# A change to a kernel

A Trainium2 kernel in raw Bass. Each change is traced through the code before it is run; then its result is given, and at the end why.

## The kernel

This version passes the check below. Parts that the changes do not touch are left out, as marked.

~~~python
import concourse.bass as bass
from concourse import mybir
from contextlib import ExitStack
F32 = mybir.dt.float32
# ... lines 5 to 11 stand in the diff
AX = mybir.AxisListType
N = 1875
E = 60000
D = 256
P = 128
# ... lines 17 to 22 left out
R2 = 2
# ... lines 24 to 26 left out
WIN = 16
WINS = -(-N // WIN)
NW = WINS * WIN
STEPS = E // P + WINS
SH = NT
KW = WIN * SH
# ... lines 33 to 35 left out
Q = 4 * P
FW = D + H
PG = 4
NG = P // PG
OPG = PG // 2 + 1
AU = 32
AS = 8
A_N = (STEPS - AS) // AU
TABS_AT = 10
NFS = 8
SC = -(-STEPS // P)
SFULL = SC - 1
GTAIL = -(-(STEPS - SFULL * P) // PG)
KOW = PG * SC * P
assert SFULL * P <= 512 and PG * P <= 512 and PG * SC * 3 * H <= 512
GB = 7
NGB = TILES // GB
assert NGB * GB == TILES and NGB % 2 == 1
NSLOT = 3
GA = 4
NPL, NPB = 2 * NSLOT, 2 * NGB
def part_tiles(m):
    lo = GB * (m // 2) + GA * (m % 2)
    return lo, lo + (GB - GA if m % 2 else GA)
def part_landed(m):
    lo, hi = part_tiles(m)
    return 16 * (hi - lo) * (m // NPL + 1)
GC_UP, GC_DOWN = 5, 4
GC_ER, GC_ET = GC_UP * (NG - 1) // GC_DOWN, SC
LINE = 4
# ... lines 66 to 73 stand in the diff
RG = 8
RGRP = -(-RSTEPS // RG)
RB8 = 8
ORING = 3
assert NT <= RRING - RB and RRING % RB == 0 and RG == 2 * RB
GROUPS = [(t, min(t + 4, NT)) for t in range(0, NT, 4)]
CW = NW // 4
CN = 3 * P
NC = NP // CN
STRIDE = -(-STEPS // LINE) * LINE
A_SLO, A_KEY, A_DJ, A_IDX, A_WS, A_WI, A_IOT = (STRIDE * i for i in range(7))
# ... lines 85 to 92 left out
A_IE = A_DG
A_RING = A_BIG
A_KO = A_RING + 2 * GB * FW
A_OHT = A_KO + 2048
A_ERW = A_OHT + 2048
# ... lines 98 to 104 stand in the diff
A_BA = A_S + H * Q
A_FA = A_ERS
A_CIN, A_CRF, A_CRB = A_SLO, A_WS, A_WS + Q
A_FL = A_DJ
A_NF, A_NL, A_NB = A_SEL + GB * FW, A_F, A_ERS + P * SC * H
assert A_S >= A_RING + 2 * GB * FW
G_EARLY = GR - 1
B_EARLY = next(m + 1 for m in range(NPB) if part_tiles(m)[1] >= G_EARLY * P)
# ... lines 113 to 115 left out
A_AL = A_SUM
A_HB = A_AL + H * Q
assert A_SK + 2 * AU <= A_ERS and GB * FW <= GR * STEPS
assert A_TB % LINE == 0 and A_OR + ORING * RG * P <= A_TB and RSTEPS <= Q
# ... lines 120 to 124 left out
A_WT = A_CH + 2 * NW
A_REM = A_WT + 12 * D
A_BI = A_REM + D
A_END = A_BI + 4 * D
# ... lines 129 to 131 left out
assert A_FB >= A_HB + D and A_OR >= A_X + NT * D
assert A_CNT + NW <= A_CH and A_B1 + R2 * NT * MW <= A_WT and A_B1 + 12 * CN <= A_CNT
SPAN = (2048 + 1 - (P - 1)) // P - 1
assert A_FS + NFS * 2 * FW <= A_END and A_BA + H * Q <= A_FA and A_FA + H * Q <= A_NB and A_NB + Q <= A_END and A_NF + Q <= A_NL and A_CRB + Q <= A_X + (NT - 1) * D and A_CH + 14 * D <= A_WT and A_CIN + 2 * Q <= A_FL and A_FL + 2 * Q <= A_WS and A_ERS + P * SC * H <= A_END and A_KO + 3 * KOW // 2 <= A_ERW
def build(nc, rec, x, xT, edge0, w0, a0l, a0r, cols, hrow, wrel, brow, wih, w1, w2, w3, b3, wp1, bp1, wl1, bl1, wr1, wp2, bp2, wl2, bl2, wr2,
          wt3, a3l, a3r, out):
    ctx = ExitStack()
    with ctx:
        sb = lambda n, s, d: ctx.enter_context(nc.sbuf_tensor(n, s, d))
# ... lines 141 to 145 left out
        sorted_t = nc.dram_tensor("sorted_records", (EP, 4), I32).ap()
        al_t = nc.dram_tensor("al_table", (NP, H), F32).ap()
        AR = sb("arena", [P, A_END], F32)
        ADJ = sb("adjacency", [P, R2, NW * SH], U16)
        ident = sb("ident", [P, P], F32)
        ones = sb("ones", [P, P], F32)
# ... lines 152 to 154 left out
        iota480 = sb("iota480", [P, R2 * KW], F16)
# ... lines 156 to 158 left out
        cnt = sb("cnt", [P, 4], F32)
        GI = sb("gather_idx", [P, 2, GB], I32)
        TCOL = sb("step_tile", [P, SC], F32)
# ... lines 162 to 166 left out
        E3 = sb("edge_ends", [P, 2, NT], I32)
        S3 = sb("scores3", [P, 3, NT * H], F32)
        SC16 = sb("edge_cols", [P, 2, H * GR], F32)
        SCOL = sb("step_times_128", [P, SC], F32)
        NXT = sb("next_tile", [P, GR, 4], I32)
        FLG = sb("unsorted_flag", [P, 1], I32)
        FLF = sb("unsorted_count", [P, 3], F32)
# ... lines 174 to 179 stand in the diff
                n *= d
            v = AR[:, off:off + n]
            if len(dims) == 2:
                v = v.rearrange("p (a b) -> p a b", b=dims[1])
            elif len(dims) == 3:
                v = v.rearrange("p (a b c) -> p a b c", b=dims[1], c=dims[2])
            return v
        EARLY = ADJ[:, :, :].rearrange("p r k -> p (r k)").bitcast(F32)
        RL = EARLY[:, 0:4 * Q].bitcast(I32)
        RLv = RL.rearrange("p (n f) -> p n f", f=4)
        LI = EARLY[:, 4 * Q:5 * Q].bitcast(I32)
        LJ = EARLY[:, 5 * Q:6 * Q].bitcast(I32)
        IDm = EARLY[:, 7 * Q:8 * Q]
        AT = EARLY[:, 8 * Q:8 * Q + 4 * Q * 2].rearrange("p (a n) -> p a n", a=2)
        TMP = EARLY[:, 16 * Q:20 * Q]
        VL = EARLY[:, 20 * Q:20 * Q + 128].rearrange("p (k n) -> p k n", k=2)
        ELS = EARLY[:, 21 * Q:21 * Q + NT * 64].rearrange("p (t n) -> p t n", n=64)
        SB0 = 24 * Q
        DT = EARLY[:, SB0:SB0 + Q]
        DLO, DHI = EARLY[:, SB0 + Q:SB0 + 2 * Q], EARLY[:, SB0 + 2 * Q:SB0 + 3 * Q]
        RT = EARLY[:, SB0 + 3 * Q:SB0 + 7 * Q].bitcast(I32)
        LD = EARLY[:, SB0 + 7 * Q:SB0 + 8 * Q]
        OL, OLT, DGc, TRI, TRIT, JNK = (EARLY[:, SB0 + 8 * Q + P * j:SB0 + 8 * Q + P * (j + 1)] for j in range(6))
        JNK4 = EARLY[:, SB0 + 11 * Q:SB0 + 12 * Q]
        HI16 = EARLY[:, SB0 + 10 * Q:SB0 + 10 * Q + 16]
        CUR = EARLY[:, SB0 + 10 * Q + 16:SB0 + 10 * Q + 32]
        TOT = EARLY[:, SB0 + 10 * Q + 32:SB0 + 10 * Q + 48]
        RNK = EARLY[:, SB0 + 10 * Q + 48:SB0 + 10 * Q + 52]
        POS = EARLY[:, SB0 + 10 * Q + 52:SB0 + 10 * Q + 53].bitcast(I32)
        RS4 = EARLY[:, SB0 + 10 * Q + 56:SB0 + 10 * Q + 60].bitcast(I32)
        NTL = GR * P
        CMR = EARLY[:, SB0:SB0 + Q].bitcast(F16)[:, 0:RSTEPS]
        WSR = EARLY[:, SB0 + Q:SB0 + Q + RSTEPS]
        IDR = EARLY[:, SB0 + 2 * Q:SB0 + 2 * Q + RSTEPS]
        IDI = EARLY[:, SB0 + 3 * Q:SB0 + 3 * Q + RSTEPS].bitcast(I32)
        SELR = EARLY[:, 53 * Q:53 * Q + GR * RSTEPS // 2].bitcast(F16).rearrange("p (g s) -> p g s", g=GR)
# ... lines 216 to 224 stand in the diff
        SUM = ar(A_SUM, Q, H)
        AL = ar(A_AL, Q, H)
# ... lines 227 to 232 stand in the diff
        KEY16 = EARLY[:, 47 * Q:47 * Q + SC * P // 2].bitcast(F16).rearrange("p (c e) -> p c e", e=P)
        OFFP = EARLY[:, 45 * Q + 8:45 * Q + 8 + P * SC].bitcast(I32)
        ERF = EARLY[:, 48 * Q:48 * Q + WINS * H].rearrange("p (w h) -> p w h", h=H)
# ... lines 236 to 242 stand in the diff
        IE = ar(A_IE, Q).bitcast(I32)
        SLOT = [ar(o, GB, FW) for o in (A_RING, A_RING + GB * FW, A_SEL)]
        PLACE = [SLOT[k // 2][:, GA:GB, :] if k % 2 else SLOT[k // 2][:, 0:GA, :] for k in range(NPL)]
        KO = [AR[:, A_KO + k * KOW // 2:A_KO + (k + 1) * KOW // 2].bitcast(F16) for k in range(3)]
        ERW = AR[:, A_ERW:A_ERS].bitcast(BF16)
        ERWv = ERW.rearrange("p (w q h) -> p w q h", q=3, h=H)
        ERS, ERSf = AR[:, A_ERS:A_ERS + P * SC * H].rearrange("p (a c h) -> p a c h", c=SC, h=H), ar(A_ERS, P * SC * H)
        ET, SELT = ar(A_ET, 2, 4 * P), ar(A_SELT, 2, 4 * P)
        S, FA, BA = ar(A_S, H, Q), ar(A_FA, H, Q), ar(A_BA, H, Q)
# ... lines 252 to 254 left out
        UNR = EARLY[0:H, 43 * Q:44 * Q]
        FB, FBf = ar(A_FB, RRING, FW), ar(A_FB, RRING * FW)
        SK = ar(A_SK, 2, AU)
# ... lines 258 to 260 left out
        MT = [AR[:, A_B1 + MW * i:A_B1 + MW * (i + 1)] for i in range(R2 * NT)]
        CNTS = ar(A_CNT, NW)
        def parts(i):
            return [MT[i].bitcast(BF16)[:, D * q:D * (q + 1)] for q in range(3)]
        WIDE = [AR[:, A_B1 + D * i:A_B1 + D * (i + 1)] for i in range(R2 * NT)]
        def chunk(at, k, wide):
            if wide:
                return AR[:, at[1] + k * NW:at[1] + (k + 1) * NW]
            return AR[:, at[0] + k * NW // 2:at[0] + (k + 1) * NW // 2].bitcast(F16)
        REM = ar(A_REM, D)
        CH1, CH2 = (A_XT + 2 * NP - NW, A_B1 + R2 * NT * D), (A_CH, A_CH)
        CNTX = ar(A_XT, NW)
# ... lines 273 to 277 left out
        CH = ar(A_CH, 2, NW)
        HC = [ar(A_WT + 1024 + k * 2 * CN, 2, CN) for k in range(2)]
        WREL = ar(A_WT, 2 * R2, D).rearrange("p (k r) n -> p k r n", k=2)
# ... lines 281 to 286 left out
        BROW = [ar(A_BI, 4 * D), ar(A_CH + 10 * D, 4 * D)]
        BPF = [AR[:, A_BI + 2 * D * j:A_BI + 2 * D * (j + 1)].bitcast(BF16) for j in range(2)]
        BP, BP2 = (f.rearrange("p (b n) -> p b n", n=D) for f in BPF)
        BSPLIT = [[AR[:, o + 2 * D * j:o + 2 * D * (j + 1)].bitcast(BF16) for j in range(3)] + [AR[:, o + 6 * D:o + (10 - k) * D]]
                  for k, o in ((1, A_WT + 1024), (0, A_CH))]
# ... lines 292 to 298 stand in the diff
            agg_evd gate_mm gate_ev c_ready tc_ready hn_ready x1_mm x1_ev x2_mm x2_ev x3_mm x3_add ld_b2 ld_wt2 ld_wt3
            p_mm p_ev hi_ready cnt_red cnt_mm big_mm o_mm o_ready nrm_done h_ready pool_gate vl3_done t_mm t_ev t_st key_mm
            key_ev er_st er_ld erw_ready kc_ev oht er_mm er_red et_mm et_ev selt sc_mm flag_cmp flag_mm
            flag_ready srt_oh srt_hist srt_add srt_pre srt_a srt_b srt_c srt_d srt_e srt_put srt_link
            srt_in srt_t srt_tv ld_sorted s3_ready s3_exp out_st dve_link""".split()
        s = {n: sem(n) for n in names}
        g_done = [sem(f"scores_gathered{i}") for i in range(NPL)]
        row_dma = [sem(f"row_buffer_moved{i}") for i in range(NRB)]
        fs_all = [16 * len(range(k, 4 * NT, NFS)) for k in range(NFS)]
# ... lines 308 to 314 stand in the diff
                skip_runtime_bounds_check_because="window and tile numbers of the walk stay in range for any sorted edges")[1]
        def kc_total(n):
            return PG // 2 * n + min(n, GTAIL)
        def xt_bank(n, q):
# ... lines 319 to 321 left out
        def _(sp):
# ... lines 323 to 333 left out
            unsorted = sp.value_load(FLG[0:1, 0:1], min_val=0, max_val=EP)
# ... lines 335 to 341 left out
            for i in range(NT * 4):
                if i == 0:
                    store_scores()
                sp.wait_ge(s["feat_ev"], i + 1)
# ... lines 346 to 349 left out
            for m in range(NPB):
                k = m % NPL
                lo, hi = part_tiles(m)
                sp.wait_ge(g_done[k], part_landed(m))
# ... lines 354 to 359 stand in the diff
                    sp.dma_start(WREL[:, :, r, :], wrel[r, :, :].rearrange("(k p) n -> p k n", k=2)).then_inc(s["ld_wt1"], 16)
# ... lines 361 to 367 stand in the diff
            for b in range(RBLK):
                t0, t1 = RB * b, min(RB * (b + 1), TILES)
                if b == 0:
                    sp.wait_ge(s["collected"], NPB)
                if b == (A_S - A_FB) // (RB * FW):
                    sp.wait_ge(s["als_mm"], H)
                if b >= NRB:
                    k = (b - NRB) % RB8
                    if k == 0:
                        n = min(RB8, RBLK - b)
                        freed = nc.values_load_multi_w_load_instructions(
                            REL[:, b - NRB:b - NRB + n], engines=[SP], min_val=RB, max_val=RSTEPS)[1]
# ... lines 380 to 385 left out
            sp.wait_ge(s["m_ev"], 3 * R2 * NC)
# ... lines 387 to 391 left out
            sp.wait_ge(s["chunk_used"], R2 * SH)
# ... lines 393 to 413 left out
        def _(pool):
            g = nc.gpsimd
            g.memset(ident[:, :], 0.0).then_inc(s["pool_link"], 1)
            g.memset(ones[:, :], 1.0)
            g.memset(ones16[:, :], 1.0)
            pool.wait_ge(s["pool_link"], 1)
            g.affine_select(out=ident[:, :], in_=ident[:, :], compare_op=ALU.not_equal, fill=1.0, base=0,
# ... lines 421 to 426 left out
            g.iota(iota480[:, :], pattern=[[1, R2 * KW]], base=0, channel_multiplier=0, allow_small_or_imprecise_dtypes=True)
# ... lines 428 to 433 left out
            unsorted = pool.value_load(FLG[0:1, 0:1], min_val=0, max_val=EP)
            with pool.If(unsorted >= 1):
# ... lines 436 to 442 left out
                with pool.Fori(0, NTL) as i:
                    pool.wait_ge(s["srt_e"], i + 1)
                    pool.sem_inc(s["pool_gate"], 1)
                    g.indirect_dma_start(out=sorted_t, out_offset=bass.IndirectOffsetOnAxis(ap=POS, axis=0),
# ... lines 447 to 451 left out
            pool.dma_start(ERF, er_t[0:NW * R8, :].rearrange("(w c) h -> c w h", c=P)).then_inc(s["er_ld"], 16)
# ... lines 453 to 456 left out
            pool.wait_ge(s["sel_free"], 1)
            for m in range(NPB):
                k = m % NPL
                if m >= NPL:
                    pool.wait_ge(row_dma[k], fs_all[k] + 16 * (m // NPL))
                    pool.wait_ge(s["collected"], m - NPL + 1)
                lo, hi = part_tiles(m)
                for t in range(lo, hi):
                    g.indirect_dma_start(out=PLACE[k][:, t - lo, :], out_offset=None, in_=feat_t,
                                         in_offset=bass.IndirectOffsetOnAxis(ap=IE[:, t:t + 1], axis=0))\
# ... lines 467 to 469 left out
            for t in range(NT):
                g.indirect_dma_start(out=AG3[:, t, :], out_offset=None, in_=al_t,
                                     in_offset=bass.IndirectOffsetOnAxis(ap=E3[:, 0, t:t + 1], axis=0)).then_inc(g3[t // 4], 16)
                g.indirect_dma_start(out=G3[:, t, :], out_offset=None, in_=xt_t,
                                     in_offset=bass.IndirectOffsetOnAxis(ap=E3[:, 1, t:t + 1], axis=0)).then_inc(g3[t // 4], 16)
        @block.scalar
        def _(act):
            a = nc.scalar
            def row_scores(i):
                c, k = i % 4, i % NFS
                a.activation(FS[:, k, :, D:FW], ELS[:, i // 4, 8 * c:8 * c + 8].rearrange("p (r h) -> p r h", h=H), ACT.Copy).then_inc(s["tab_st"], 1)
            for i in range(NT * 4):
# ... lines 482 to 488 left out
                a.activation(FS[:, i % NFS, :, 0:D], PS[i % 4][:, :].rearrange("p (r d) -> p r d", d=D), ACT.Copy).then_inc(s["feat_ev"], 1)
                if i >= NFS:
                    row_scores(i)
            def collect(m):
# ... lines 493 to 503 stand in the diff
            act.wait_ge(s["er_st"], 16)
            act.wait_ge(s["erw_ready"], 1)
            for g in range(NG):
                if g >= 3:
                    act.wait_ge(s["er_mm"], g - 2)
                for j in range(PG // 2, PG):
                    act.wait_ge(s["kb_mm"], PG * g + j + 1)
                    a.activation(KO[g % 3][:, 512 * j:512 * j + SFULL * P], PS[j][:, 0:SFULL * P], ACT.Copy).then_inc(s["kc_ev"], 1)
# ... lines 512 to 518 stand in the diff
            for c in range(SC):
                act.wait_ge(s["et_mm"], c + 1)
                if c >= 2:
# ... lines 522 to 547 stand in the diff
                if g == G_EARLY:
                    for b in range(max(got, B_EARLY), NPB):
                        collect(b)
                act.wait_ge(s["lane_mm"], g + 1)
                a.activation(S[:, :, P * g:P * (g + 1)], PS[g][:, :].rearrange("p (h e) -> p h e", h=H), ACT.Copy)\
# ... lines 553 to 556 left out
            for h in range(H):
                act.wait_ge(s["als_mm"], h + 1)
                a.activation(AL[:, :, h], PS[h][:, :], ACT.Copy).then_inc(s["als_ev"], 1)
# ... lines 560 to 562 left out
            def xt_evac(n, q):
                act.wait_ge(s["xt_mm"], 8 * n + 2 * q + 1)
                w = min(512, NP - 512 * q)
                a.activation(XT[:, 0, 512 * q:512 * q + w], PS[xt_bank(n, q)][:, 0:w], ACT.Copy).then_inc(s["xt_eva"], 1)
            act.wait_ge(s["flag_ready"], 2)
            large = act.value_load(FLG[0:1, 0:1], min_val=0, max_val=P)
# ... lines 569 to 574 left out
            def message(n, bank, wide):
                dst = WIDE[n % (R2 * NT)] if wide else parts(n % (R2 * NT))[0]
                a.activation(dst, PS[bank][:, 0:D], ACT.Relu).then_inc(s["hi_ready"], 1)
            def messages1(wide):
                for i in range(R2 * NC + 1):
                    if i < R2 * NC:
# ... lines 581 to 591 left out
                act.wait_ge(s["m_mm"], 3 * R2 * NC)
                for c in range(R2 * SH):
                    r, sh = c // SH, c % SH
                    if c >= 2:
                        act.wait_ge(s["chunk_used"], c - 1)
                    a.activation(chunk(CH1, c % 2, wide), ADJ[:, r, :].rearrange("p (n s) -> p n s", s=SH)[:, :, sh],
                                 ACT.Copy).then_inc(s["chunk_ready"], 1)
# ... lines 599 to 602 left out
            def agg_evac(dst, total):
                act.wait_ge(s["chunk_used"], total)
                for j in range(4):
                    a.activation(dst[:, 1, CW * j:CW * (j + 1)], PS[4 + j][:, 0:CW], ACT.Copy).then_inc(s["agg_eva"], 1)
            agg_evac(XT, R2 * SH)
            def cast2(v, c, wide):
                if c >= 2:
                    act.wait_ge(s["chunk_used"], (R2 + v) * SH + c - 1)
                a.activation(chunk(CH2, c % 2, wide), ADJ[:, 0, :].rearrange("p (n s) -> p n s", s=SH)[:, :, c],
                             ACT.Copy).then_inc(s["chunk_ready"], 1)
# ... lines 613 to 666 left out
            for t in range(NT):
                act.wait_ge(s["t_mm"], t + 1)
                a.activation(XT3[:, t, :], PS[t % 4][:, 0:D + 2 * H], ACT.Copy).then_inc(s["t_ev"], 1)
# ... lines 670 to 675 left out
        def _(dve):
            v = nc.vector
            chain = [0]
            def link(ins):
                chain[0] += 1
                ins.then_inc(s["dve_link"], 1)
                dve.wait_ge(s["dve_link"], chain[0])
            LDv = LD.rearrange("p (g e) -> p g e", g=GR)
            LIf = EARLY[:, 7 * Q:8 * Q].rearrange("p (g e) -> p g e", g=GR)
            def sort_records():
# ... lines 686 to 701 left out
                with dve.Fori(0, NTL) as i:
                    v.tensor_scalar(OL, iota128[:, :], DLO[:, bass.ds(i, 1)], None, ALU.is_equal)
                    v.tensor_scalar(HI16, iota16[:, :], DHI[:, bass.ds(i, 1)], None, ALU.is_equal).then_inc(s["srt_oh"], 1)
# ... lines 705 to 718 left out
                with dve.Fori(0, NTL) as i:
                    col = bass.ds(i, 1)
                    v.tensor_scalar(OL, iota128[:, :], DLO[:, col], None, ALU.is_equal)
                    v.tensor_scalar(HI16, iota16[:, :], DHI[:, col], None, ALU.is_equal)
                    v.tensor_scalar(DGc, ident[:, :], DT[:, col], None, ALU.mult).then_inc(s["srt_oh"], 1)
# ... lines 724 to 735 left out
                    v.tensor_copy(RS4, RT[:, bass.ds(i * 4, 4)])
# ... lines 737 to 750 left out
            unsorted = dve.value_load(FLG[0:1, 0:1], min_val=0, max_val=EP)
            with dve.If(unsorted >= 1):
                sort_records()
            v.tensor_single_scalar(LI, RLv[:, :, 0], P - 1, ALU.bitwise_and)
            link(v.tensor_single_scalar(LJ, RLv[:, :, 0], 7, ALU.arith_shift_right))
            v.tensor_copy(Fl[:, 0, :], LI)
            v.scalar_tensor_tensor(Fl[:, 1, :], RLv[:, :, 2], float(KW), LJ, ALU.mult, ALU.add)
            v.tensor_copy(Fl[:, 2, :], RLv[:, :, 1])
            link(v.scalar_tensor_tensor(IDm, RLv[:, :, 1], float(R8), RLv[:, :, 3], ALU.mult, ALU.add))
            dve.wait_ge(s["consts"], 1)
            for g in range(GR):
                v.tensor_scalar(LKEY[:, g, P:P + 1], pcol[:, g:g + 1], float(P), None, ALU.mult)
            v.memset(cnt[:, 0:1], 0.0)
            link(v.memset(cnt[:, 2:3], 0.0))
            for g in range(GR):
                v.tensor_scalar(LKEY[:, g, 0:P], IDm[:, P * g:P * (g + 1)], LKEY[:, g, P:P + 1], None, ALU.add)
            v.scalar_tensor_tensor(Fl[:, 3, :], RLv[:, :, 0], float(R8), RLv[:, :, 3], ALU.mult, ALU.add)\
# ... lines 768 to 780 left out
            for g in range(GR):
                last = v.tensor_scalar(DG[:, P * g:P * (g + 1)], ident[:, :], DST[:, g, P - 1:P], None, ALU.mult)
            last.then_inc(s["diag_done"], 1)
# ... lines 784 to 786 left out
            dve.wait_ge(s["bc_mm"], 1)
            link(v.tensor_scalar(TMP[:, 0:Q], PS[4][:, :], w16col[:, 0:1], 0.0, ALU.is_lt, ALU.add, accum_out=cnt[:, 0:1]))
            link(v.tensor_scalar(TMP[:, 0:Q], PS[4][:, :], LKEY[:, 0, P:P + 1], 0.0, ALU.is_lt, ALU.add, accum_out=cnt[:, 2:3]))
            v.tensor_tensor(cnt[:, 1:2], cnt[:, 0:1], pcol[:, 0:1], ALU.add)
            link(v.tensor_tensor(cnt[:, 3:4], cnt[:, 2:3], pcol[:, 0:1], ALU.add))
# ... lines 792 to 797 stand in the diff
            link(v.tensor_scalar(WSR, PS[7][:, 0:RSTEPS], 1.0, None, ALU.subtract))
            link(v.memset(OFFP, 0))
            for c in range(SC):
                n = min(P, STEPS - P * c)
                v.tensor_scalar(OFFP.rearrange("p (a c) -> p a c", c=SC)[:, 0:n, c], WS[:, P * c:P * c + n], float(3 * H), None, ALU.mult)
            link(v.tensor_tensor(TMP[:, 1024:1024 + STEPS], IOT, WS, ALU.subtract))
# ... lines 804 to 807 left out
            v.tensor_copy(FL16.rearrange("p f n -> p (f n)"), Fl[:, 0:3, :].rearrange("p f n -> p (f n)")).then_inc(s["sel_ready"], 1)
            dve.wait_ge(s["fld_mm"], 1)
            v.tensor_copy(SLO[:, 0:512], PS[4][:, :])
            v.tensor_copy(SLO[:, 512:STEPS], PS[5][:, 0:STEPS - 512]).then_inc(s["fld_ev"], 1)
            dve.wait_ge(s["fld_mm"], 2)
            v.scalar_tensor_tensor(DJ[:, 0:512], WS[:, 0:512], -float(WIN), PS[6][:, :], ALU.mult, ALU.add)
            v.scalar_tensor_tensor(DJ[:, 512:STEPS], WS[:, 512:STEPS], -float(WIN), PS[7][:, 0:STEPS - 512], ALU.mult, ALU.add)\
             .then_inc(s["fld_ev"], 1)
            dve.wait_ge(s["fld_ev"], 2)
            link(v.tensor_scalar(TMP[:, 0:STEPS], DJ, 0.0, 1e6, ALU.is_lt, ALU.mult))
            link(v.tensor_scalar(TMP[:, 1024:1024 + STEPS], DJ, float(WIN - 1), 1e6, ALU.is_gt, ALU.mult))
            link(v.tensor_tensor(KEY, TMP[:, 0:STEPS], TMP[:, 1024:1024 + STEPS], ALU.add))
            link(v.scalar_tensor_tensor(KEY, DJ, float(SH), KEY, ALU.mult, ALU.add))
            dve.wait_ge(s["fld_mm"], 3)
# ... lines 822 to 827 left out
            last.then_inc(s["selr_ready"], 1)
            dve.wait_ge(s["selr_ready"], 1)
            link(v.tensor_single_scalar(IDI, IDI, RRING - 1, ALU.bitwise_and))
            link(v.tensor_scalar(WSR, WSR, float(D), None, ALU.mult))
            v.scalar_tensor_tensor(RTAB, IDI, float(FW * PACK), WSR, ALU.mult, ALU.add).then_inc(s["steps_done"], 1)
            for c in range(SC):
                link(v.tensor_scalar(SCOL[:, c:c + 1], pcol[:, 0:1], float(P * c), float(P), ALU.add, ALU.mult))
            for c in range(SC):
# ... lines 836 to 843 left out
            dve.wait_ge(s["key_mm"], SC)
            dve.wait_ge(s["djr_mm"], 1)
            v.scalar_tensor_tensor(DJR, WSR, -float(P) / D, PS[4][:, 0:RSTEPS], ALU.mult, ALU.add).then_inc(s["sel_free"], 1)
# ... lines 847 to 888 left out
            def compare(g):
# ... lines 890 to 894 left out
                half = KO[g % 3][:, PG // 2 * 512:KOW if g < GTAIL else PG * SFULL * P]
                v.tensor_scalar(half, half, pcol[:, 0:1], None, ALU.is_equal).then_inc(s["oht"], 1)
            def sum_parts(g):
                dve.wait_ge(s["er_mm"], g + 1)
                n = PG * SC
                v.tensor_reduce(ERSf[:, n * H * g:n * H * (g + 1)],
                                PS[4 + g % 2][:, 0:n * 3 * H].rearrange("p (s q h) -> p s h q", q=3, h=H), AX.X, ALU.add)\
                 .then_inc(s["er_red"], 1)
            for g in range(NG):
# ... lines 904 to 907 left out
                    rest_of_links(g - 3)
            sum_parts(NG - 1)
            for c in range(SC):
                n = min(P, STEPS - P * c)
# ... lines 912 to 955 stand in the diff
            keep = SC16[:, 0, :].rearrange("p (h g) -> p h g", h=H)
            carry = [PS[6 + j][:, 0:GR * H].rearrange("p (g h) -> p h g", h=H) for j in range(2)]
            def scan(dst, src, back, ops, heads, lo, hi):
                rev = (lambda ap: ap[:, ::-1]) if back else (lambda ap: ap)
                for h in heads:
                    ins = v.tensor_tensor_scan(rev(dst[:, h, P * lo:P * hi]), rev(FL[:, back, P * lo:P * hi]),
                                               rev(src[:, h, P * lo:P * hi]), -BIG if ops[0] == ALU.add else 0.0, *ops)
# ... lines 963 to 980 left out
            for lo, hi in ((0, G_EARLY), (G_EARLY, GR)):
                dve.wait_ge(s["lane_ev"], hi)
                part = S[:, :, P * lo:P * hi]
                link(v.scalar_tensor_tensor(part, part, 0.2, part, ALU.mult, ALU.max))
                forward = scan(FA, S, 0, (ALU.add, ALU.max), range(H), lo, hi)
                if hi == GR:
                    forward.then_inc(s["tail_ready"], 1)
                backward = scan(BA, S, 1, (ALU.add, ALU.max), range(H), lo, hi)
# ... lines 989 to 1003 left out
            def weigh(b):
# ... lines 1005 to 1008 left out
                al = AL[:, t0:t1, :].rearrange("p t (h a) -> p t h a", a=1).to_broadcast([P, t1 - t0, H, HD])
                v.tensor_tensor(rows, rows, al, ALU.mult).then_inc(s["r_wgt"], 1)
            def places(i):
# ... lines 1012 to 1014 left out
                v.tensor_tensor(OHR[:, i % ORING, 0:n * P].rearrange("p (s j) -> p s j", j=P),
                                iota128[:, :].rearrange("p (a j) -> p a j", a=1).to_broadcast([P, n, P]),
                                DJR[:, RG * i:RG * i + n].rearrange("p (s a) -> p s a", a=1).to_broadcast([P, n, P]),
# ... lines 1018 to 1027 left out
            def bias_parts(n, k):
                row = lambda ap: ap[0:3, 0:n * D]
                part = lambda q: ident[0:3, q:q + 1]
                hi, mid, lo, rem = BSPLIT[k]
                link(v.tensor_copy(row(hi), row(BROW[k])))
                link(v.tensor_tensor(row(rem), row(BROW[k]), row(hi), ALU.subtract))
                link(v.tensor_copy(row(mid), row(rem)))
                link(v.tensor_tensor(row(lo), row(rem), row(mid), ALU.subtract))
                link(v.tensor_scalar(row(BPF[k]), row(hi), part(0), None, ALU.mult))
                link(v.scalar_tensor_tensor(row(BPF[k]), row(mid), part(1), row(BPF[k]), ALU.mult, ALU.add))
                v.scalar_tensor_tensor(row(BPF[k]), row(lo), part(2), row(BPF[k]), ALU.mult, ALU.add).then_inc(s["bias_ready"], 1)
# ... lines 1039 to 1082 left out
            def rest(n, slot, bank, done, before):
                hi, mid, lo = parts(slot)
# ... lines 1085 to 1089 left out
                v.tensor_tensor(lo, REM, mid, ALU.subtract).then_inc(done, 1)
# ... lines 1091 to 1102 left out
            def agg_evac(dst, total):
# ... lines 1104 to 1106 left out
                v.memset(dst[:, :, NW:NP], 0.0).then_inc(s["agg_evd"], 1)
            dve.wait_ge(s["chunk_ready"], SH)
            link(v.tensor_tensor(ADJ[:, 0, :], ADJ[:, 0, :], ADJ[:, 1, :], ALU.add))
            link(v.tensor_reduce(CNTX, ADJ[:, 0, :].rearrange("p (n s) -> p n s", s=SH), AX.X, ALU.add))
            dve.wait_ge(s["chunk_used"], R2 * SH)
# ... lines 1112 to 1207 left out
            for q, (t0, t1) in enumerate(GROUPS):
# ... lines 1209 to 1220 left out
                for t in range(t0, t1):
                    gv = G3[:, t, 0:D].rearrange("p (h d) -> p h d", h=H)
                    ins = v.tensor_tensor(gv, gv, S3[:, 0, H * t:H * t + H].rearrange("p (h a) -> p h a", a=1).to_broadcast([P, H, HD]), ALU.mult)
# ... lines 1224 to 1227 left out
                for t in range(t0, t1):
                    xv = X[:, t, :].rearrange("p (h d) -> p h d", h=H)
                    ins = v.tensor_tensor(xv, xv, T64[:, t, :].rearrange("p (a d) -> p a d", a=1).to_broadcast([P, H, HD]), ALU.add)
# ... lines 1231 to 1244 left out
        def _(pe):
            mm = nc.tensor.matmul
            tr = nc.tensor.transpose
            pe.wait_ge(s["consts"], 1)
            pe.wait_ge(s["flag_cmp"], 1)
            mm(PS[0][:, 0:1], ones[:, :], FLF[:, 0:1], start=True, stop=True).then_inc(s["flag_mm"], 1)
            pe.wait_ge(s["flag_ready"], 1)
            unsorted = pe.value_load(FLG[0:1, 0:1], min_val=0, max_val=EP)
            with pe.If(unsorted >= 1):
                pe.wait_ge(s["srt_a"], 1)
                for g in range(GR):
                    ins = tr(PS[1][:, P * g:P * (g + 1)], LD[:, P * g:P * (g + 1)], ident[:, :])
# ... lines 1257 to 1262 left out
                mm(PS[1][:, 0:16], ones[:, :], CUR, start=True, stop=True)
                mm(PS[2][:, 0:16], TRIT, CUR, start=True, stop=True).then_inc(s["srt_pre"], 1)
                with pe.Fori(0, NTL) as i:
                    pe.wait_ge(s["srt_oh"], i + (NTL + 1))
                    mm(PS[1][:, 0:P], ones[:, :], DGc, start=True, stop=True)
                    tr(PS[2][:, 0:P], OL, ident[:, :])
# ... lines 1269 to 1272 left out
            for g in range(GR):
                ins = tr(PS[4][:, P * g:P * (g + 1)], Fl[:, 3, P * g:P * (g + 1)], ident[:, :])
# ... lines 1275 to 1282 left out
            def last_destinations():
                pe.wait_ge(s["diag_done"], 1)
                pe.wait_ge(s["idx_ev"], 1)
                mm(PS[4][:, :], ones[:, :], DG, start=True, stop=True).then_inc(s["bc_mm"], 1)
            def windows_begun():
# ... lines 1288 to 1293 stand in the diff
            def select(lhs, b0):
                for (bank, lo, hi) in ((b0, 0, 512), (b0 + 1, 512, STEPS)):
                    for g in range(GR):
                        ins = mm(PS[bank][:, 0:hi - lo], lhs(g), SEL16[:, g, lo:hi], start=(g == 0), stop=(g == GR - 1))
                return ins
            def step_field(n, f):
                if n == 0:
                    pe.wait_ge(s["sel_ready"], 1)
                if n >= 2:
                    pe.wait_ge(s["fld_ev"], n - 1)
                select(lambda g: FL16[:, f, P * g:P * (g + 1)], 4 + 2 * (n % 2)).then_inc(s["fld_mm"], 1)
            def step_keys(c):
                pe.wait_ge(s["fld_ev"], 2)
# ... lines 1307 to 1313 left out
            def row_places():
                pe.wait_ge(s["selr_ready"], 1)
                pe.wait_ge(s["steps_done"], 1)
                for g in range(GR):
                    ins = mm(PS[4][:, 0:RSTEPS], FL16[:, 2, P * g:P * (g + 1)], SELR[:, g, :], start=(g == 0), stop=(g == GR - 1))
                ins.then_inc(s["djr_mm"], 1)
# ... lines 1320 to 1322 left out
            between.update({30 + 2 * c: (lambda c=c: step_keys(c)) for c in range(SC)})
            pe.wait_ge(s["ld_xt"], 16)
            pe.wait_ge(s["ld_w0"], 16)
            for i in range(4 * NT):
# ... lines 1327 to 1329 left out
                if i >= 4:
                    pe.wait_ge(s["feat_ev"], i - 3)
# ... lines 1332 to 1336 left out
            for j in range(2):
                for g in range(GR):
                    ins = tr(PS[4 + j][0:H, P * g:P * (g + 1)], RD[:, j, H * g:H * (g + 1)], ident[:, :])
            ins.then_inc(s["flags_mm"], 1)
            pe.wait_ge(s["flag_cmp"], 2)
            mm(PS[6][:, 0:1], ones[:, :], FLF[:, 2:3], start=True, stop=True).then_inc(s["big_mm"], 1)
            pe.wait_ge(s["steps_done"], 1)
            pe.wait_ge(s["erw_ready"], 1)
            pe.wait_ge(s["key_ev"], SC)
            pe.wait_ge(s["feat_ev"], NT * 4)
            def broadcast_keys(g):
                for j in range(PG):
# ... lines 1349 to 1355 left out
                    row = ident16[:, p:p + 1].to_broadcast([P, P])
# ... lines 1357 to 1360 left out
            def er_group(g):
                offs = offsets(PE, PG * SC * g, PG * SC, 3 * H * (WINS - 1), OFFP)
                pe.wait_ge(s["oht"], OPG * (g + 1))
                if g >= 2:
                    pe.wait_ge(s["er_red"], g - 1)
                for j in range(PG):
                    for c in range(SC if g < GTAIL else SFULL):
                        k = SC * j + c
                        lo = 512 * j + P * c if c < SFULL else 512 * PG + P * j
                        ins = mm(PS[4 + g % 2][:, 3 * H * k:3 * H * (k + 1)], KO[g % 3][:, lo:lo + P],
                                 ERW[:, bass.ds(offs[k], 3 * H)], start=True, stop=True)
                ins.then_inc(s["er_mm"], 1)
            broadcast_keys(0)
            for g in range(NG):
                if g + 1 < NG:
                    broadcast_keys(g + 1)
                er_group(g)
            pe.wait_ge(s["er_red"], NG)
            def step_transposes(c):
                n = min(P, STEPS - P * c)
                if c >= 2:
                    pe.wait_ge(s["et_ev"], c - 1)
                for h in range(H):
                    ins = tr(PS[4 + c % 2][0:n, P * h:P * (h + 1)], ERS[:, 0:n, c, h], ident[:, :])
                ins.then_inc(s["et_mm"], 1)
            step_transposes(0)
            for c in range(SC):
                if c + 1 < SC:
                    step_transposes(c + 1)
                n = min(P, STEPS - P * c)
                pe.wait_ge(s["et_ev"], c + 1)
                pe.wait_ge(s["selt"], c + 1)
# ... lines 1393 to 1411 stand in the diff
                if g == G_EARLY:
                    pe.wait_ge(s["collected"], NPB)
                for h in range(H):
# ... lines 1415 to 1421 stand in the diff
                    pe.wait_ge(s["tail_ready"], 2 * n + i + 1)
                    for g in range(GR):
                        ins = tr(PS[bank][0:H, P * g:P * (g + 1)], ends[:, :, g], ident[:, :])
                    ins.then_inc(s["tail_mm"], 1)
                for i, row in enumerate((CIF, CIB)):
                    pe.wait_ge(s["cin_ready"], 2 * n + i + 1)
                    for g in range(GR):
                        ins = tr(PS[6 + i][:, H * g:H * (g + 1)], row[:, P * g:P * (g + 1)], ident[0:H, 0:H])
                    ins.then_inc(s["cin_mm"], 1)
            pe.wait_ge(s["flag_ready"], 2)
            large = pe.value_load(FLG[0:1, 0:1], min_val=0, max_val=P)
            def bias_rows(t):
                mm(BANKS[:, D * t:D * (t + 1)], ones[0:1, :], HB[0:1, :], start=(t % 2 == 0), stop=False, skip_group_check=True)
            for h in range(H):
                pe.wait_ge(s["alpha_ready"], h + 1)
                for g in range(GR):
                    ins = tr(PS[h][:, P * g:P * (g + 1)], S[:, h, P * g:P * (g + 1)], ident[:, :])
# ... lines 1439 to 1447 left out
            for st in range(RSTEPS):
                if st % RK == 0:
                    places = offsets(PE, st, min(RK, RSTEPS - st), (RRING - 1) * FW * PACK + (NT - 1) * D, RTAB)
# ... lines 1451 to 1454 left out
                out_at = nc.s_assert_within(places[st % RK] & (PACK - 1), 0, (NT - 1) * D, skip_runtime_bounds_check_because="a row tile's number times its width")
                mm(BANKS[:, bass.ds(out_at, D)], OHR[:, (st // RG) % ORING, P * (st % RG):P * (st % RG + 1)],
                   FBf[:, bass.ds(places[st % RK] >> 12, D)], start=False, stop=False, skip_group_check=True).then_inc(s["r_mm"], 1)
            def transpose_x(n, q, src, ready, before):
# ... lines 1459 to 1461 left out
                for k in range(2):
                    for j in range(min(4, NT - 4 * q)):
                        ins = tr(PS[xt_bank(n, q) + k][:, P * j:P * (j + 1)], src[:, 4 * q + j, P * k:P * (k + 1)], ident[:, :])
# ... lines 1465 to 1488 left out
            for i in range(R2 * NC):
                if i and i + 1 < R2 * NC:
# ... lines 1491 to 1501 left out
            pe.wait_ge(s["m_ev"], 3 * R2 * NC)
# ... lines 1503 to 1645 left out
def kernel(**inputs):
# ... lines 1647 to 1650 left out
    for name, a in layout(inputs):
        arrays["in_" + name] = a
        args.append(nc.dram_tensor("in_" + name, a.shape, mybir.dt.from_np(a.dtype), kind="ExternalInput").ap())
    args.append(nc.dram_tensor("out_0", (N, D), F32, kind="ExternalOutput").ap())
# ... lines 1655 to 1657 left out
~~~

## The check

Each version is built for the chip and then run in the instruction-level simulator with its race detector on. The run must end, and the outputs must be finite and agree with the reference within bounds. A version can fail by a data race, a semaphore race, a deadlock, NaN or inf, wrong values, a read of memory that it has not written, or a refusal by the build. The simulator fills memory that was never written with NaN and refuses most reads of bytes that still belong to an earlier tile.

## Change 1, to the kernel above

~~~diff
--- before.py
+++ after.py
@@ -5,7 +5,7 @@
 F16 = mybir.dt.float16
 BF16 = mybir.dt.bfloat16
 I32 = mybir.dt.int32
-SP, DVE, PE = mybir.EngineType.SP, mybir.EngineType.DVE, mybir.EngineType.PE
+SP, PE, ACTE = mybir.EngineType.SP, mybir.EngineType.PE, mybir.EngineType.Activation
 U16 = mybir.dt.uint16
 ALU = mybir.AluOpType
 ACT = mybir.ActivationFunctionType
@@ -66,8 +66,9 @@
 RSTEPS = E // P + NT
 RB = 4
 RK, PACK = 4, 4096
-OPACK = 2 ** 15
-assert STEPS % 2 == 0 and AU % 2 == 0 and KW * WINS < OPACK
+CBANKS = 4
+CLOAD = 8
+assert AS % CLOAD == 0 and AU % CLOAD == 0 and STEPS < PACK
 RBLK = -(-TILES // RB)
 RRING = 32
 NRB = RRING // RB
@@ -98,7 +99,6 @@
 A_ERS = A_ERW + WINS * 3 * H // 2
 A_OH = A_OHT
 A_SK = A_OH + AS * (P // 2 + KW)
-A_EV = A_ERS
 A_ET = A_KO
 A_SELT = A_ET + 2 * 4 * P
 A_S = A_RING + 4096
@@ -174,6 +174,7 @@
         RD = sb("lane_ends", [P, 2, GR * H], F32)
         BANKS = ctx.enter_context(nc.psum_tensor("bank", [P, 8 * 512], F32))
         PS = [BANKS[:, 512 * i:512 * (i + 1)] for i in range(8)]
+        CBANK = BANKS[:, 4 * 512:(4 + CBANKS) * 512]
         def ar(off, *dims, dt=None):
             n = 1
             for d in dims:
@@ -216,9 +217,7 @@
         SEL16 = EARLY[:, 50 * Q:50 * Q + GR * STEPS // 2].bitcast(F16).rearrange("p (g s) -> p g s", g=GR)
         FL16 = EARLY[:, SB0 + 4 * Q:SB0 + 4 * Q + 3 * Q // 2].bitcast(F16).rearrange("p (f n) -> p f n", f=3)
         SLO, KEY, DJ, IDX, WS, IOT = (ar(o, STEPS) for o in (A_SLO, A_KEY, A_DJ, A_IDX, A_WS, A_IOT))
-        OFF = ar(A_WI, STEPS // 2).bitcast(I32)
-        WSI = ar(A_WS, STEPS).bitcast(I32)
-        WSI2 = WSI.rearrange("p (n k) -> p n k", k=2)
+        CT = ar(A_WI, STEPS).bitcast(I32)
         SEL = ar(A_SEL, GR, STEPS)
         Fl = ar(A_F, 4, Q)
         DST = Fl[:, 2, :].rearrange("p (g e) -> p g e", g=GR)
@@ -227,6 +226,7 @@
         DJR = ar(A_DJR, RSTEPS)
         RTAB = ar(A_TB, RSTEPS).bitcast(I32)
         HB = ar(A_HB, D)
+        ENDS = ar(A_HB, WINS)[0:1, :].bitcast(I32)
         OHR = ar(A_OR, ORING, RG * P)
         DG = EARLY[:, 43 * Q:44 * Q]
         LKEY = EARLY[:, 44 * Q:44 * Q + GR * (P + 1)].rearrange("p (g e) -> p g e", g=GR)
@@ -236,7 +236,6 @@
         ERG = EARLY[:, 49 * Q:49 * Q + WINS * H].rearrange("p (w h) -> p w h", h=H)
         OHS = [AR[:, A_OH + k * (P // 2 + KW):A_OH + k * (P // 2 + KW) + P // 2].bitcast(F16) for k in range(AS)]
         OHK = [AR[:, A_OH + k * (P // 2 + KW) + P // 2:A_OH + (k + 1) * (P // 2 + KW)].bitcast(F16) for k in range(AS)]
-        EV = [AR[:, A_EV + k * KW:A_EV + (k + 1) * KW].bitcast(U16).rearrange("p (r k) -> p r k", r=R2) for k in range(AS)]
         W0 = ar(A_W0, 2, R8 * D)
         XT0 = ar(A_XT0, 2, NP)
         FS = ar(A_FS, NFS, 2 * FW).rearrange("p k (r d) -> p k r d", d=FW)
@@ -292,7 +291,7 @@
         GT = ar(A_B1, 6, CN)
         CC, HN, X1, X2 = ar(A_B1 + 6 * CN, 2, CN), ar(A_B1 + 8 * CN, 2, CN), ar(A_B1 + 10 * CN, CN), ar(A_B1 + 11 * CN, CN)
         names = """bias_ready turn_cols kb_mm ld_rec ld_w0 ld_xt ld_at ld_e3 consts fields idx_mm idx_ev vl_done tab_mm tab_ev tab_st feat_mm
-            feat_ev diag_done bc_mm sel_free collected cmp_done ws_mm selr_ready djr_mm sel_ready fld_mm fld_ev steps_done a_oh a_mm a_ev a_add
+            feat_ev diag_done bc_mm sel_free collected cmp_done ws_mm selr_ready djr_mm sel_ready fld_mm fld_ev steps_done ends_mm ends_ready counts_table a_oh a_mm a_free
             pool_link lane_mm lane_ev flags_in flags_mm tail_ready tail_mm cin_ready cin_mm exp_ready exp_done
             alpha_ready als_mm als_ev r_oh r_wgt r_mm ld_hb ld_x ld_bc ld_wt1 ht_ready ht_add
             var_ready std_ready ln_done xt_mm xt_eva xt_evd h_mm h_ev m_mm m_ev chunk_ready chunk_used agg_eva
@@ -308,7 +307,7 @@
         g3 = [sem(f"rows_gathered{i}") for i in range(len(GROUPS))]
         parts_all = [fs_all[k] + (16 * ((NPB + NPL - 1 - k) // NPL) if k < NPL else 0) for k in range(NRB)]
         REL = S3.rearrange("p a b -> p (a b)")[0:1, 0:RBLK - NRB].bitcast(I32)
-        def offsets(engine, step, n, most, table=OFF):
+        def offsets(engine, step, n, most, table):
             return nc.values_load_multi_w_load_instructions(
                 table[0:1, bass.ds(step, n)],
                 engines=[engine], min_val=0, max_val=most,
@@ -354,6 +353,7 @@
                 sp.dma_start(rows_b[:, lo:hi, :], PLACE[k]).then_inc(row_dma[k], 16)
             for k in range(NPL):
                 sp.wait_ge(row_dma[k], parts_all[k])
+            sp.wait_ge(s["a_free"], CBANKS + WINS)
             sp.dma_start(HB[0:1, :], hrow).then_inc(s["ld_hb"], 16)
             def first_weights():
                 for r in range(R2):
@@ -361,7 +361,6 @@
                 for i, b in enumerate((brow[0:1, :], brow[1:2, :], b3)):
                     sp.dma_start(BROW[0][0:3, D * i:D * (i + 1)], b.broadcast_to([3, D])).then_inc(s["ld_wt1"], 16)
             def load_x():
-                sp.wait_ge(s["a_add"], STEPS + 1)
                 sp.wait_ge(s["ht_ready"], 1)
                 sp.dma_start(X[:, 0:NT - 1, :], x[0:(NT - 1) * P, :].rearrange("(t p) d -> p t d", p=P)).then_inc(s["ld_x"], 16)
                 sp.dma_start(X[0:NLAST, NT - 1, :], x[(NT - 1) * P:N, :]).then_inc(s["ld_x"], 16)
@@ -493,11 +492,9 @@
                 lo, hi = part_tiles(m)
                 act.wait_ge(g_done[m % NPL], part_landed(m))
                 a.activation(SUM[:, lo:hi, :], PLACE[m % NPL][:, :, D:FW], ACT.Copy).then_inc(s["collected"], 1)
-            ZN = NW * SH * R2 // 2
-            Z0 = 44 * Q
-            ZW = Z0 // NG
-            def zero(lo, hi):
-                return a.activation(EARLY[:, lo:hi], ones[:, 0:1].to_broadcast([P, hi - lo]), ACT.Copy, scale=0.0)
+            def clear_bank(k):
+                a.activation(PS[4 + k][:, 0:R2 * KW], ones[:, 0:1].to_broadcast([P, R2 * KW]), ACT.Copy, scale=0.0)\
+                 .then_inc(s["a_free"], 1)
             for k in range(NFS):
                 act.wait_ge(row_dma[k], fs_all[k])
             act.wait_ge(s["feat_mm"], NT * 4)
@@ -512,7 +509,6 @@
                 if g < GTAIL:
                     a.activation(KO[g % 3][:, PG * 512:PG * 512 + PG * P], PS[6 + g % 2][:, 0:PG * P], ACT.Copy)\
                      .then_inc(s["kc_ev"], 1)
-                zero(ZW * g, ZW * (g + 1))
                 for m in range(GC_UP * (g - 1) // GC_DOWN if g else 0, GC_UP * g // GC_DOWN):
                     collect(m)
             act.wait_ge(s["er_mm"], NG)
@@ -522,26 +518,25 @@
                     act.wait_ge(s["sc_mm"], c - 1)
                 n = min(P, STEPS - P * c)
                 a.activation(ET[0:n, c % 2, :], PS[4 + c % 2][0:n, :], ACT.Copy).then_inc(s["et_ev"], 1)
-                z = Z0 + (ZN - Z0) // SC * c
-                cleared = zero(z, z + (ZN - Z0) // SC if c < SC - 1 else ZN)
                 collect(GC_ER + c)
-            cleared.then_inc(s["a_add"], 1)
-            def a_evac(i, st):
-                act.wait_ge(s["a_mm"], i * AU + (st + 1))
-                a.activation(EV[st % AS].rearrange("p r k -> p (r k)"), PS[4 + st % 4][:, 0:R2 * KW], ACT.Copy)\
-                 .then_inc(s["a_ev"], 1)
-            for st in range(AS):
-                a_evac(0, st)
+            act.wait_ge(s["et_mm"], SC)
+            act.wait_ge(s["er_red"], NG)
+            for k in range(CBANKS):
+                clear_bank(k)
+            act.wait_ge(s["ends_ready"], 1)
             got = GC_ER + GC_ET
-            for n in range(A_N):
-                for u in range(AU):
-                    a_evac(n, AS + u)
-                    due = GC_ER + GC_ET + (NPB - 2 - GC_ER - GC_ET) * (AU * n + u + 1) // (A_N * AU)
-                    while got < due:
-                        collect(got)
-                        got += 1
-            for st in range(AS + A_N * AU, STEPS):
-                a_evac(0, st)
+            for w in range(WINS):
+                if w % CLOAD == 0:
+                    ends = nc.values_load_multi_w_load_instructions(
+                        ENDS[0:1, w:w + min(CLOAD, WINS - w)], engines=[ACTE], min_val=1, max_val=STEPS)[1]
+                act.wait_ge(s["a_mm"], ends[w % CLOAD])
+                a.activation(ADJ[:, :, KW * w:KW * (w + 1)],
+                             PS[4 + w % CBANKS][:, 0:R2 * KW].rearrange("p (r k) -> p r k", r=R2), ACT.Copy)
+                clear_bank(w % CBANKS)
+                due = GC_ER + GC_ET + (NPB - 2 - GC_ER - GC_ET) * (w + 1) // WINS
+                while got < due:
+                    collect(got)
+                    got += 1
             for b in range(got, B_EARLY):
                 collect(b)
             for g in range(GR):
@@ -792,6 +787,8 @@
             v.tensor_scalar(CMR, IOT[:, 0:RSTEPS], cnt[:, 3:4], None, ALU.is_ge)
             CMP = TMP[:, 0:STEPS // 2 + 1].bitcast(F16)[:, 0:STEPS]
             v.tensor_scalar(CMP, IOT, cnt[:, 1:2], None, ALU.is_ge).then_inc(s["cmp_done"], 1)
+            dve.wait_ge(s["ends_mm"], 1)
+            v.tensor_copy(ENDS[0:1, 0:WINS], PS[4][0:1, 1:WINS + 1]).then_inc(s["ends_ready"], 1)
             dve.wait_ge(s["ws_mm"], 1)
             v.tensor_scalar(WS[:, 0:512], PS[5][:, :], 1.0, None, ALU.subtract)
             v.tensor_scalar(WS[:, 512:STEPS], PS[6][:, 0:STEPS - 512], 1.0, None, ALU.subtract)
@@ -912,44 +909,28 @@
                 if c >= 2:
                     dve.wait_ge(s["sc_mm"], c - 1)
                 v.tensor_scalar(SELT[0:n, c % 2, :], IOT[0:n, 0:Q], TCOL[0:n, c:c + 1], None, ALU.is_equal).then_inc(s["selt"], 1)
-            link(v.tensor_scalar(WSI, WS, float(KW), None, ALU.mult))
-            link(v.tensor_single_scalar(OFF, WSI2[:, :, 1], 15, ALU.logical_shift_left))
-            link(v.tensor_tensor(OFF, OFF, WSI2[:, :, 0], ALU.bitwise_or))
-            def pair_offsets(step, n):
-                low = KW * (WINS - 1)
-                pairs = offsets(DVE, step, n // 2, low * (OPACK + 1))
-                at = []
-                for pair in pairs:
-                    for half in (pair & (OPACK - 1), pair >> 15):
-                        at.append(nc.s_assert_within(half, 0, low, skip_runtime_bounds_check_because="a window's number times its width"))
-                return at
+            link(v.tensor_copy(CT, WS))
+            link(v.tensor_single_scalar(CT, CT, CBANKS - 1, ALU.bitwise_and))
+            link(v.tensor_scalar(WS, WS, 1.0, float(PACK), ALU.add, ALU.mult))
+            v.scalar_tensor_tensor(CT, CT, 512.0, WS, ALU.mult, ALU.add).then_inc(s["counts_table"], 1)
             def onehots(st, lo, key):
                 v.tensor_scalar(OHS[st % AS], iota128[:, :], lo, None, ALU.is_equal)
                 v.tensor_scalar(OHK[st % AS], iota480[:, :], key, None, ALU.is_equal).then_inc(s["a_oh"], 1)
-            def add_step(i, st, off):
-                dve.wait_ge(s["a_ev"], i * AU + (st + 1))
-                dve.wait_ge(s["a_add"], i * AU + (st + 1))
-                dst = ADJ[:, :, bass.ds(off, KW)]
-                v.tensor_tensor(dst, dst, EV[st % AS], ALU.add).then_inc(s["a_add"], 1)
-            dve.wait_ge(s["a_add"], 1)
             def step_cols(st):
                 return SLO[:, st:st + 1], KEY[:, st:st + 1]
             for st in range(AS):
                 onehots(st, *step_cols(st))
             with dve.Fori(0, A_N) as i:
-                offs = pair_offsets(i * (AU // 2), AU)
                 dve.wait_ge(s["a_oh"], i * AU + AS)
                 v.tensor_copy(SK, SLO_KEY[:, :, bass.ds(i * AU + AS, AU)]).then_inc(s["turn_cols"], 1)
                 dve.wait_ge(s["turn_cols"], i + 1)
                 for u in range(AU):
-                    add_step(i, u, offs[u])
+                    dve.wait_ge(s["a_mm"], i * AU + (u + 1))
                     onehots(AS + u, SK[:, 0, u:u + 1], SK[:, 1, u:u + 1])
-            offs = pair_offsets(A_N * AU // 2, STEPS - A_N * AU)
-            for st in range(A_N * AU, STEPS):
-                add_step(0, st, offs[st - A_N * AU])
-                if st + AS < STEPS:
-                    onehots(AS + st, *step_cols(AS + st))
-            dve.wait_ge(s["a_add"], STEPS + 1)
+            for st in range(AS + A_N * AU, STEPS):
+                dve.wait_ge(s["a_mm"], st - AS + 1)
+                onehots(st, *step_cols(st))
+            dve.wait_ge(s["a_oh"], STEPS)
             v.memset(X[:, NT - 1, :], 0.0).then_inc(s["ht_ready"], 1)
             flat = lambda ap: ap.rearrange("p h n -> p (h n)")
             edge = lambda ap, e: ap.rearrange("p h (g e) -> p h g e", g=GR)[:, :, :, e]
@@ -1288,6 +1269,7 @@
                 pe.wait_ge(s["tab_ev"], 2)
                 pe.wait_ge(s["cmp_done"], 1)
                 CMP = TMP[:, 0:STEPS // 2 + 1].bitcast(F16)[:, 0:STEPS]
+                tr(PS[4][0:1, 0:P], cnt[:, 1:2], ident[:, :]).then_inc(s["ends_mm"], 1)
                 mm(PS[5][:, :], ones16[:, :], CMP[:, 0:512], start=True, stop=True)
                 mm(PS[6][:, 0:STEPS - 512], ones16[:, :], CMP[:, 512:STEPS], start=True, stop=True)
                 mm(PS[7][:, 0:RSTEPS], ones16[:, :], CMR, start=True, stop=True).then_inc(s["ws_mm"], 1)
@@ -1393,19 +1375,25 @@
                 for g in range(GR):
                     ins = mm(PS[g][:, :], SELT[0:n, c % 2, P * g:P * (g + 1)], ET[0:n, c % 2, :], start=(c == 0), stop=False)
                 ins.then_inc(s["sc_mm"], 1)
-            pe.wait_ge(s["steps_done"], 1)
-            def count(i, st):
+            pe.wait_ge(s["counts_table"], 1)
+            most = PACK * WINS + 512 * (CBANKS - 1)
+            def count(i, st, word):
                 pe.wait_ge(s["a_oh"], i * AU + (st + 1))
-                if st >= 4:
-                    pe.wait_ge(s["a_ev"], i * AU + (st - 3))
-                mm(PS[4 + st % 4][:, 0:R2 * KW], OHS[st % AS], OHK[st % AS], start=True, stop=True).then_inc(s["a_mm"], 1)
+                pe.wait_ge(s["a_free"], word >> 12)
+                at = nc.s_assert_within(word & (PACK - 1), 0, 512 * (CBANKS - 1), skip_runtime_bounds_check_because="a bank of the window's ring")
+                mm(CBANK[:, bass.ds(at, R2 * KW)], OHS[st % AS], OHK[st % AS], start=False, stop=False, skip_group_check=True)\
+                    .then_inc(s["a_mm"], 1)
+            words = offsets(PE, 0, AS, most, CT)
             for st in range(AS):
-                count(0, st)
+                count(0, st, words[st])
             with pe.Fori(0, A_N) as i:
                 for u in range(AU):
-                    count(i, AS + u)
+                    if u % CLOAD == 0:
+                        words = offsets(PE, i * AU + (AS + u), CLOAD, most, CT)
+                    count(i, AS + u, words[u % CLOAD])
+            words = offsets(PE, AS + A_N * AU, STEPS - AS - A_N * AU, most, CT)
             for st in range(AS + A_N * AU, STEPS):
-                count(0, st)
+                count(0, st, words[st - AS - A_N * AU])
             pe.wait_ge(s["collected"], B_EARLY)
             pe.wait_ge(s["pool_link"], 3)
             for g in range(GR):
@@ -1415,7 +1403,7 @@
                     ins = mm(PS[g][:, P * h:P * (h + 1)], SUM[:, P * g:P * (g + 1), h], ident[:, :],
                              start=False, stop=(h == H - 1))
                 ins.then_inc(s["lane_mm"], 1)
-            pe.wait_ge(s["a_ev"], STEPS)
+            pe.wait_ge(s["a_free"], CBANKS + WINS)
             for n in range(2):
                 for i, (src, e, bank) in enumerate(((FA, P - 1, 5), (BA, 0, 4))):
                     ends = src.rearrange("p h (g e) -> p h g e", g=GR)[:, :, :, e]
~~~

### Trace

**Step 1. Hunks in order.**
- Enums: `DVE` is dropped and `ACTE` added.
- `OPACK` goes; `CBANKS = 4` and `CLOAD = 8` come in.
- `A_EV`, `EV`, `OFF` and `WSI` go. `CBANK` covers PSUM banks 4 to 7. `CT` is int32 at `A_WI`. `ENDS` is int32 on partition 0 at `A_HB`.
- Semaphores: `a_ev` and `a_add` go; `ends_mm`, `ends_ready`, `counts_table` and `a_free` come in.
- SP: the `HB` load waits for `a_free`; `load_x` loses its `a_add` wait.
- ACT: zeroing of EARLY goes. It clears four banks, then per window copies a bank to `ADJ` and clears it.
- DVE: copies `ENDS`, builds `CT`, and makes one-hots gated by `a_mm`.
- PE: transposes `cnt`, then accumulates each window at a bank read from `CT`.

**Step 2. Constants.** NT = 15, WINS = 118, NW = 1888, STEPS = 468 + 118 = 586, KW = 240, R2*KW = 480. A_N = 578 // 32 = 18, so steps 0-7, 8-583 and 584-585 form the three stretches. STRIDE = 588. The new assert holds: 8 % 8, 32 % 8, 586 < 4096.

**Step 3. Are the ends right?** `cnt[:, 1:2]` is the number of groups whose last destination lies below 16w, plus w: the first step of window w. `tr(PS[4][0:1, 0:P], cnt[:, 1:2], ident[:, :])` puts it in a row, and `PS[4][0:1, 1:WINS + 1]` takes entries 1 to 118, so `ENDS[w]` is where window w+1 begins. `ENDS[0]` is at least 1, matching `min_val=1`. `ENDS[117]` should be 586, given padding that sorts past every window. `WS` comes from the same `cnt` through `CMP`, so the two agree.

**Step 4. Bank 4 around that transpose.** PE waits `cmp_done`, which DVE signals after both reads of PS[4]. DVE waits `ends_mm` before the copy. The next writer of bank 4 shown is `step_field(0)`, behind `sel_ready`, which DVE raises later in its queue. Feature matmuls use `PS[i % 4]`. No overlap remains there.

**Step 5. Where `ENDS` lives.** 118 words fit in the 256 of HB. The value must survive from the window stage to the last ACT load at w = 112. `SUM` ends exactly at `A_HB`, so `collect` stays below it. The printed assert puts `A_FB` at or past `A_HB + D`, and ring loads wait for all collects. The HB load now waits `a_free >= 122`, past the last load. The placement of `A_SUM`, `A_IE`, `A_W0` and `A_FS` is left out, so overlap with one of those cannot be read off here.

**Step 6. `CT`.** `tensor_copy(CT, WS)` gives an integer window, then `& 3`, then WS becomes (WS+1)*4096, then CT = bank*512 + that. Window 0: 4096. Window 5: 512 + 24576 = 25088. Window 117: bank 1, 512 + 483328 = 483840. All are below 2^24, hence exact in the fp32 path. The bound `most` is 4096*118 + 1536 = 484864. CT takes 586 of the 588 words. The three links and `counts_table` order it before PE's loads. The old code also destroyed WS here, through WSI.

**Step 7. `a_free` arithmetic.** Four initial clears give 4; window w's clear gives 5 + w. A step of window w needs the clear after window w-4, count 5 + w - 4 = w + 1, and PE waits `word >> 12` = w + 1. First: window 0 waits 1. Middle: window 50 waits 51, given after window 46. Last: 117 waits 118, given after window 113. The final total is 4 + 118 = 122, as SP and PE wait. ACT alone increments it.

**Step 8. `a_mm` and the one-hot ring.** ACT waits `a_mm >= ends[w]`; PE finishes matmuls in order, as the Trainium skill's TensorE page says, so all of windows 0 to w are in. DVE in trip i, u waits `a_mm >= 32i + u + 1` and rewrites the slot of step 32i + u: i=0,u=0 waits 1 and rewrites slot 0; i=17,u=31 waits 576 and writes step 583. Tail: 584 waits 577, 585 waits 578. PE's `a_oh` thresholds match 1 to 586. SK is rewritten only after `a_oh` reaches 32i + 8.

Does a cycle arise? PE stalls on `a_free` for window w+4 only once windows below it are counted, so ACT can always evacuate w. The 8 one-hots need no ACT progress. ACT's collects wait for gathers, whose limits are `collected` and row moves on SP. SP's new wait comes after those moves. No cycle.

**Step 9. Accumulation without a start flag.** `start=False` over stale written-bits: the bank holds zeros from ACT, so adding and overwriting agree; the Trainium skill's PSUM page says a zero seed is safe either way on trn2. After the first matmul the 480 columns' bits are set and later ones add. The next window starts from zeros again. The open score groups sit in banks 0 to 3, and no start flag is raised in banks 4 to 7 during counting.

**Step 10. First clears.** Could something still hold banks 4 to 7? `er_red` NG closes DVE's reads of 4 and 5, `et_mm` SC closes PE's writes, ACT's own ET copies precede, and ACT is the reader of the key tails in 6 and 7. The flag read of PS[6] precedes on DVE's queue. During counting, PE and ACT are never in one bank, by step 7. The copy then clear of one bank sit on ACT's strict FIFO; the clear writes columns in the order the copy read them.

**Step 11. `ADJ` unzeroed.** 240*118 = 28320 = NW*SH, so the windows cover both relations fully and no zeroing is needed. The key layout r*240 + d*15 + tile matches `"p (r k) -> p r k"`. ADJ aliases EARLY; the first write follows `er_mm` NG and `et_mm` SC, when the old code had also cleared all of it. DVE's later add in ADJ waits `chunk_ready` from ACT, and ACT's own later chunk reads follow PE's work after `a_free` 122.

**Step 12. Removed waits.** DVE now passes to the X memset with up to 8 matmuls still running. `A_X` is not printed; the assert on `A_CRB + Q` keeps CRB below X's last tile, and if X starts with SLO then the tile at 3584 lies past CT, which ends at 3526. `S` and `BA` overlap the one-hots (A_RING + 5688 on), but both follow `lane_mm`, which PE issues after every count. `load_x` keeps `ht_ready`; its call site is left out. It would cover FL and CIN, still wanted by the scans, so its call presumably sits late.

**Step 13. Legality.** `at` is at most 1536, plus 480 gives 2016 of 2048, inside one bank. Loads start at 0, 32i+8+u (u multiple of 8), 584 with n = 2; the last in-loop load ends at 584. PE and ACT write legal places; u16 goes to SBUF. Waits on register expressions occur already (`i * AU`).

**Step 14. Weighing.** No printed line fails. The riskiest access is the matmul into a runtime-chosen bank that ACT recycles; `pe.wait_ge(s["a_free"], word >> 12)` closes it. Residual doubt sits with the early life of `ENDS` at `A_HB` and with `load_x`. Forecast: the version should pass.

Verdict before the run: it passes the check (chance of passing: 77 in 100).

### Result

The version failed with a data race.

~~~text
RaceCondition: Single-core race (core 0)
WRITE(bank) without proper synchronization with prior op READ(bank) which is Activation instruction #250, but this WRITE is only synchronized with Activation instructions through #246.
Prior Instruction I-4161 : ACT Activation wait:S[sc_mm]>=3 out=[dt.float32@arena_set+15004:[[23608, 74], [1, 512]]] in=[dt.float32@bank_set+2048:[[4096, 74], [1, 512]], 0, 1, 0] func=ActivationFunctionType.Copy  update:S[et_ev]++1
Current Instruction I-4166 : ACT Activation wait:S[er_red]>=32 out=[dt.float32@bank_set+2048:[[4096, 128], [1, 480]]] in=[dt.float32@ones_set:[[128, 128], [0, 480]], 0, 0, 0] func=ActivationFunctionType.Copy  update:S[a_free]++1
~~~

## Why change 1 failed

Another version passed the same check. Against the failing version (the hunks that bear on the fault; 6 others are left out):

~~~diff
--- before.py
+++ after.py
@@ -291,7 +291,7 @@
         GT = ar(A_B1, 6, CN)
         CC, HN, X1, X2 = ar(A_B1 + 6 * CN, 2, CN), ar(A_B1 + 8 * CN, 2, CN), ar(A_B1 + 10 * CN, CN), ar(A_B1 + 11 * CN, CN)
         names = """bias_ready turn_cols kb_mm ld_rec ld_w0 ld_xt ld_at ld_e3 consts fields idx_mm idx_ev vl_done tab_mm tab_ev tab_st feat_mm
-            feat_ev diag_done bc_mm sel_free collected cmp_done ws_mm selr_ready djr_mm sel_ready fld_mm fld_ev steps_done ends_mm ends_ready counts_table a_oh a_mm a_free
+            feat_ev diag_done bc_mm sel_free collected cmp_done ws_mm selr_ready djr_mm sel_ready fld_mm fld_ev steps_done ends_mm ends_ready counts_table a_ev a_oh a_mm a_free
             pool_link lane_mm lane_ev flags_in flags_mm tail_ready tail_mm cin_ready cin_mm exp_ready exp_done
             alpha_ready als_mm als_ev r_oh r_wgt r_mm ld_hb ld_x ld_bc ld_wt1 ht_ready ht_add
             var_ready std_ready ln_done xt_mm xt_eva xt_evd h_mm h_ev m_mm m_ev chunk_ready chunk_used agg_eva
@@ -520,9 +520,10 @@
                 a.activation(ET[0:n, c % 2, :], PS[4 + c % 2][0:n, :], ACT.Copy).then_inc(s["et_ev"], 1)
                 collect(GC_ER + c)
             act.wait_ge(s["et_mm"], SC)
+            act.wait_ge(s["et_ev"], SC)
             act.wait_ge(s["er_red"], NG)
-            for k in range(CBANKS):
-                clear_bank(k)
+            for w in range(CBANKS):
+                clear_bank((w + 1) % CBANKS)
             act.wait_ge(s["ends_ready"], 1)
             got = GC_ER + GC_ET
             for w in range(WINS):
@@ -531,8 +532,10 @@
                         ENDS[0:1, w:w + min(CLOAD, WINS - w)], engines=[ACTE], min_val=1, max_val=STEPS)[1]
                 act.wait_ge(s["a_mm"], ends[w % CLOAD])
                 a.activation(ADJ[:, :, KW * w:KW * (w + 1)],
-                             PS[4 + w % CBANKS][:, 0:R2 * KW].rearrange("p (r k) -> p r k", r=R2), ACT.Copy)
-                clear_bank(w % CBANKS)
+                             PS[4 + (w + 1) % CBANKS][:, 0:R2 * KW].rearrange("p (r k) -> p r k", r=R2), ACT.Copy).then_inc(s["a_ev"], 1)
+                if w:
+                    act.wait_ge(s["a_ev"], w)
+                    clear_bank(w % CBANKS)
                 due = GC_ER + GC_ET + (NPB - 2 - GC_ER - GC_ET) * (w + 1) // WINS
                 while got < due:
                     collect(got)
~~~

The pair is two ACT instructions on PSUM bank 4. I-4161 is the `ET` copy for c = 4: `PS[4 + c % 2]` is bank 4, n = 586 - 512 = 74, and it carries `wait:S[sc_mm]>=3`. I-4166 is `clear_bank(0)`, which writes 480 columns of that bank on all 128 partitions.

The waits before the clear are `et_mm` SC and `er_red` NG. Neither follows the last copy's own increment, `et_ev` = 5. The last link back to ACT's copies is `sc_mm >= 3`, which implies `et_ev >= 3`, the copy for c = 2. That is likely #246: copy and collect alternate, so c = 4 is #250.

The message gives the deciding rule: ACT issue order alone does not order a later write after an earlier read.

In the passing kernel ACT only read bank 4 after this copy. The next writer was PE, which had waited `et_ev` c + 1.

`act.wait_ge(s["et_ev"], SC)` cures this pair. The window loop held the same pattern, an `ADJ` copy then `clear_bank(w % CBANKS)` (not run). The repair adds `a_ev`, waits for `w`, and clears one window later.

Chip harm is unclear. The Trainium skill's PSUM page calls ScalarE strict FIFO, and its ScalarE page says back-to-back ACTIVATEs overlap by about 93 ns.

The trace in hindsight. Step 10 asked the right question about banks 4 to 7, but closed it with "ACT's own ET copies precede" and, for the loop, "sit on ACT's strict FIFO; the clear writes columns in the order the copy read them". It took queue order for completion order.

The printed code showed the gap. The copy increments `et_ev`, yet only PE's waits on it are shown; the new ACT code waits on `et_mm`, `er_red`, `ends_ready` and `a_mm`. DVE's `link` helper, which increments a semaphore and waits for it on the same engine, shows how this kernel orders dependent instructions of one engine. Step 6 even counted three links in the `CT` code without applying that idea to ACT.

Step 14 then named the recycled bank as the riskiest access but closed it with PE's `a_free` wait. That orders PE after the clear but does not order the clear itself after ACT's read before it. The counts in steps 7 and 8 hold on a recount.

To carry over. When a change in raw code makes an engine overwrite a PSUM bank that the same engine has just read, look for a wait that covers that read, direct or through another engine, or an explicit drain; queue order did not satisfy this checker.
